# A change to a kernel

A Trainium2 kernel in Tile for eight cores. Each change is traced through the code before it is run; then its result is given, and at the end why.

## The inputs

From the reference program:

~~~python
kernel_name = 'mk_adaln_d1_jaxref_r4_1923bd'
~~~

The reference program's inputs, by name, type and shape, before any split over the cores:

~~~text
L0_attn_x: bfloat16 [2, 2048, 256]
L0_attn_Wq: bfloat16 [2, 128, 256]
L0_attn_Wk: bfloat16 [128, 256]
L0_attn_Wv: bfloat16 [128, 256]
L0_attn_Wo: bfloat16 [256, 256]
L0_ffn_Wg: bfloat16 [256, 8]
L0_ffn_bg: bfloat16 [8]
L0_ffn_Wt: bfloat16 [256, 1]
L0_ffn_bt: bfloat16 [1]
L0_ffn_W1: bfloat16 [8, 256, 1024]
L0_ffn_b1: bfloat16 [8, 1024]
L0_ffn_W2: bfloat16 [8, 1024, 256]
L0_ffn_b2: bfloat16 [8, 256]
L0_c: bfloat16 [2, 256]
L0_wmod: bfloat16 [256, 1536]
~~~

## The kernel

This version passes the check below.

~~~python
from contextlib import ExitStack
import numpy as np
import ml_dtypes
import concourse.bass as bass
from concourse import mybir
BF = mybir.dt.bfloat16
F32 = mybir.dt.float32
ACT = mybir.ActivationFunctionType
OP = mybir.AluOpType
AX = mybir.AxisListType
PSUM = bass.MemoryType.PSUM
NOSYNC = mybir.DependencyInfo(mybir.DependencyClass.NoSync, mybir.DependencyReason.DATA)
SYNC = mybir.DependencyInfo(mybir.DependencyClass.Sync, mybir.DependencyReason.DATA)
def input_shard_spec():
    return {"L0_attn_x": ("core_a", None, None), "L0_c": ("core_a", None)}
def _tables():
    hs = 128
    i = np.arange(hs // 2)
    theta = 10000.0 ** (-4.0 * i.astype(np.float32) / hs)
    tab = np.zeros((4, 128, 3, 512), np.float32)
    p = np.arange(128)
    for j in range(4):
        t = (512 * np.arange(4)[:, None] + 4 * p[None, :] + j).reshape(-1)
        ang = t[None, :].astype(np.float32) * theta[:, None].astype(np.float32)
        cos, sin = np.cos(ang), np.sin(ang)
        tab[j, 0::2, 0], tab[j, 1::2, 0] = cos, cos
        tab[j, 0::2, 1], tab[j, 1::2, 1] = -sin, sin
        for jp in range(4):
            tab[j, :, 2, jp * 128:(jp + 1) * 128] = (4 * p[:, None] + jp) <= (4 * p[None, :] + j)
    eye = np.eye(128, dtype=np.float32)
    swap = eye.reshape(128, 64, 2)[:, :, ::-1].reshape(128, 128)
    ident = np.concatenate([eye, swap], axis=1)
    bf = ml_dtypes.bfloat16
    return tab.reshape(4, 128, 1536).astype(bf), ident.astype(bf)
def kernel(tc, ins, outs):
    nc = tc.nc
    out = outs[0]
    x = ins["L0_attn_x"]
    tab_np, ident_np = _tables()
    tab_d = nc.inline_tensor(tab_np, name="ropemask")
    ident_d = nc.inline_tensor(ident_np, name="identswap")
    j = nc.sync.partition_id() % 4
    es = ExitStack()
    with es:
        cst = es.enter_context(tc.sbuf_pool(name="cst", bufs=1))
        sm = es.enter_context(tc.sbuf_pool(name="sm", bufs=2))
        ps = es.enter_context(tc.tile_pool(name="ps", bufs=1, space=PSUM))
        def big(name):
            return ps.tile([128, 4, 256], F32, name=name, tag="S", bufs=2)
        def mid(shape, dt, name):
            return ps.tile(shape, dt, name=name, tag="O", bufs=2)
        def misc(shape, dt, name):
            return ps.tile(shape, dt, name=name, tag="misc", bufs=2)
        es.enter_context(tc.manual_schedule())
        b4 = (nc.vector.partition_id() // 4) * 4
        nc.scalar.preload_act_table_set("natural_log_exp_and_others")
        cT = cst.tile([128, 2], BF, name="cT")
        ident = cst.tile([128, 256], BF, name="ident")
        wmod = cst.tile([128, 2, 1536], BF, name="wmod")
        wmv = ins["L0_wmod"].rearrange("(t p) n -> p t n", p=128)
        wq = cst.tile([128, 4, 256], BF, name="wq")
        xt = cst.tile([128, 4, 256], BF, name="xt")
        tab = cst.tile([128, 3, 512], BF, name="tab")
        wo = cst.tile([128, 2, 256], BF, name="wo")
        wgt = cst.tile([128, 2, 9], BF, name="wgt")
        bgt = cst.tile([1, 9], BF, name="bgt")
        b1r = cst.tile([64, 128], BF, name="b1r")
        b2t = cst.tile([8, 256], BF, name="b2t")
        xv = x[0].rearrange("(s p k) d -> p s k d", s=4, p=128, k=4)
        nc.scalar.dma_start(out=ident[:], in_=ident_d[:, :])
        nc.scalar.dma_start(out=wq[:, 2, :], in_=ins["L0_attn_Wk"][:, :])
        nc.scalar.dma_start(out=wq[:, 3, :], in_=ins["L0_attn_Wv"][:, :])
        for a in range(2):
            nc.sync.dma_start(out=xt[:, 2 * a:2 * a + 2, :],
                              in_=xv[:, 2 * a:2 * a + 2, bass.ds(j, 1), :].rearrange("p s k d -> p s (k d)"))
        nc.sync.dma_start(out=wmod[:, :, 0:512], in_=wmv[:, :, 0:512])
        nc.sync.dma_start(out=tab[:], in_=tab_d[bass.ds(j, 1), :, :].rearrange("o p n -> p (o n)"))
        nc.sync.dma_start(out=wmod[:, :, 512:1536], in_=wmv[:, :, 512:1536])
        nc.gpsimd.dma_start(out=cT[:], in_=ins["L0_c"].rearrange("o (t p) -> p (o t)", p=128))
        nc.gpsimd.dma_start(out=wq[:, 0:2, :], in_=ins["L0_attn_Wq"].rearrange("h k d -> k h d"))
        epst = cst.tile([128, 1], F32, name="epst")
        nc.vector.memset(epst[:], 1e-5)
        nhalf = cst.tile([128, 1], F32, name="nhalf")
        nc.gpsimd.memset(nhalf[:], -0.5)
        ones = cst.tile([128, 128], BF, name="ones")
        nc.gpsimd.memset(ones[:], 1.0)
        Vc = cst.tile([128, 4, 4, 130], BF, name="Vc")
        nc.gpsimd.memset(Vc[:, :, :, 128:129], 1.0)
        nc.gpsimd.dma_start(out=wgt[:, :, 0:8], in_=ins["L0_ffn_Wg"].rearrange("(t p) n -> p t n", p=128))
        nc.gpsimd.dma_start(out=wgt[:, :, 8:9], in_=ins["L0_ffn_Wt"].rearrange("(t p) n -> p t n", p=128))
        nc.gpsimd.dma_start(out=bgt[:, 0:8], in_=ins["L0_ffn_bg"].rearrange("(o e) -> o e", o=1))
        nc.gpsimd.dma_start(out=bgt[:, 8:9], in_=ins["L0_ffn_bt"].rearrange("(o e) -> o e", o=1))
        nc.gpsimd.dma_start(out=wo[:], in_=ins["L0_attn_Wo"].rearrange("(t p) n -> p t n", p=128))
        nc.gpsimd.dma_start(out=b1r[:], in_=ins["L0_ffn_b1"].rearrange("e (f p) -> (e f) p", p=128))
        nc.gpsimd.dma_start(out=b2t[:], in_=ins["L0_ffn_b2"][:, :])
        W1 = [cst.tile([128, 2, 1024], BF, name=f"w1_{e}") for e in range(8)]
        W2 = [cst.tile([128, 8, 256], BF, name=f"w2_{e}") for e in range(8)]
        def load_w1(e):
            return nc.sync.dma_start(out=W1[e][:], in_=ins["L0_ffn_W1"][e].rearrange("(t p) f -> p t f", p=128))
        def load_w2(e):
            return nc.sync.dma_start(out=W2[e][:], in_=ins["L0_ffn_W2"][e].rearrange("(t p) d -> p t d", p=128))
        idn = ident[:, 0:128]
        swp = ident[:, 128:256]
        Kc = cst.tile([128, 4, 4, 128], BF, name="Kc")
        qT = cst.tile([128, 4, 2, 128], BF, name="qT")
        kv = [cst.tile([128, 256], BF, name=f"kv{s}") for s in range(4)]
        evr = [cst.tile([128, 8, 256], BF, name=f"evr{s}") for s in range(4)]
        fin = [cst.tile([128, 8, 256], BF, name=f"fin{s}") for s in range(4)]
        res = [cst.tile([128, 256], BF, name=f"res{s}") for s in range(4)]
        x1 = cst.tile([128, 4, 256], F32, name="x1")
        h2T = [cst.tile([128, 2, 256], BF, name=f"h2T{a}") for a in range(2)]
        acc = cst.tile([128, 4, 256], F32, name="acc")
        cc = es.enter_context(tc.collective(
            replica_groups=[list(range(8))],
            shared_outs=[t[:] for t in evr] + [t[:] for t in fin], sems=8))
        ce = sm.tile([128, 2], F32, name="ce")
        nc.scalar.activation(ce[:], cT[:], ACT.Exp, scale=-1.0)
        nc.vector.tensor_scalar_add(ce[:], ce[:], 1.0)
        nc.vector.reciprocal(ce[:], ce[:])
        sc = cst.tile([128, 2], BF, name="sc")
        nc.vector.tensor_mul(sc[:], cT[:], ce[:])
        wT = cst.tile([128, 2, 7, 128], BF, name="wT")
        def transpose_w(ws, lo, dt):
            pw = ps.tile([128, 4, 128], BF, name="pw", tag="S", bufs=2)
            for i, w in enumerate(ws):
                nc.tensor.transpose(pw[:, i, :], wq[:, w if w < 4 else w - 4, dt * 128:(dt + 1) * 128], idn if w < 4 else swp)
            nc.scalar.copy(out=wT[:, dt, lo:lo + len(ws), :], in_=pw[:, 0:len(ws), :])
        for dt in range(2):
            transpose_w((2, 6, 3), 0, dt)
        modc = cst.tile([128, 12], F32, name="modc")
        def mod_cols(cols):
            pm = misc([128, 8], F32, "pm")
            for i, col in enumerate(cols):
                for t in range(2):
                    nc.tensor.matmul(pm[:, i:i + 1], lhsT=wmod[:, t, col:col + 128], rhs=sc[:, t:t + 1],
                                     start=(t == 0), stop=(t == 1))
            return pm
        mv = cst.tile([128, 4, 2], F32, name="mv")
        lv = cst.tile([128, 4], F32, name="lv")
        rstd = cst.tile([128, 4], F32, name="rstd")
        xn = cst.tile([128, 4, 256], BF, name="xn")
        hT = [cst.tile([128, 2, 256], BF, name=f"hT{a}") for a in range(2)]
        def rope_mm(wi, wsi, a, tag="S"):
            pk = ps.tile([128, 2, 256], F32, name="pk", tag=tag, bufs=2)
            for v, w in enumerate((wi, wsi)):
                for dt in range(2):
                    nc.tensor.matmul(pk[:, v, :], lhsT=wT[:, dt, w, :], rhs=hT[a][:, dt, :], start=(dt == 0), stop=(dt == 1))
            return pk
        def rope_mul(pk, a):
            ra = sm.tile([128, 256], BF, name="ra")
            rb = sm.tile([128, 256], BF, name="rb")
            nc.vector.tensor_mul(ra[:], pk[:, 0, :], tab[:, 0, a * 256:(a + 1) * 256])
            nc.vector.tensor_mul(rb[:], pk[:, 1, :], tab[:, 1, a * 256:(a + 1) * 256])
            return ra, rb
        sts = [None] * 4
        def ln_stats(s):
            sts[s] = sm.tile([128, 6], F32, name="st", bufs=4)
            nc.vector.bn_stats(out=sts[s][:], in_=xt[:, s, :])
        def ln_rstd(a):
            for s in (2 * a, 2 * a + 1):
                nc.vector.bn_aggr(out=mv[:, s, :], in_=sts[s][:])
            sl = slice(2 * a, 2 * a + 2)
            nc.scalar.activation(lv[:, sl], mv[:, sl, 1], ACT.Ln, bias=epst[:])
            nc.scalar.activation(rstd[:, sl], lv[:, sl], ACT.Exp, scale=-0.5)
        def ln_apply(a):
            for s in (2 * a, 2 * a + 1):
                nc.vector.tensor_scalar(out=xn[:, s, :], in0=xt[:, s, :], scalar1=mv[:, s, 0:1],
                                        scalar2=rstd[:, s:s + 1], op0=OP.subtract, op1=OP.mult)
        def h_transpose(a):
            pt = mid([128, 2, 256], BF, "pt")
            for i in range(2):
                for dt in range(2):
                    nc.tensor.transpose(pt[:, dt, i * 128:(i + 1) * 128], xn[:, 2 * a + i, dt * 128:(dt + 1) * 128], idn)
            return pt
        def h_evac(a, pt):
            nc.scalar.activation(hT[a][:, 0, :], pt[:, 0, :], ACT.Identity, bias=modc[:, 0:1], scale=modc[:, 2:3])
            nc.vector.tensor_scalar(out=hT[a][:, 1, :], in0=pt[:, 1, :], scalar1=modc[:, 3:4], scalar2=modc[:, 1:2],
                                    op0=OP.mult, op1=OP.add)
        def v_mm(a):
            pv = misc([128, 2, 128], F32, "pv")
            for i in range(2):
                for dt in range(2):
                    nc.tensor.matmul(pv[:, i, :], lhsT=hT[a][:, dt, i * 128:(i + 1) * 128], rhs=wT[:, dt, 2, :],
                                     start=(dt == 0), stop=(dt == 1))
            return pv
        triggers = []
        def send_kv(a, pk, pv):
            for i in range(2):
                nc.scalar.copy(out=kv[2 * a + i][:, 128:256], in_=pv[:, i, :])
            ra, rb = rope_mul(pk, a)
            for i in range(2):
                s = 2 * a + i
                nc.vector.tensor_add(kv[s][:, 0:128], ra[:, i * 128:(i + 1) * 128], rb[:, i * 128:(i + 1) * 128])
                inc = cc.remote_dma_broadcast_einops(evr[s][:], kv[s][:], remote_sem=cc.sems[s], repeat="R p f -> S p R f")
                triggers.append(cc.last_trigger)
                cc.wait_inc(cc.sems[s], inc, acquire=[evr[s][:]])
        def q_rope(a, h, pq):
            ra, rb = rope_mul(pq, a)
            nc.vector.tensor_add(qT[:, 2 * a:2 * a + 2, h, :], ra[:].rearrange("p (s t) -> p s t", s=2),
                                 rb[:].rearrange("p (s t) -> p s t", s=2))
        gt = cst.tile([128, 4], F32, name="gt")
        pmc = cst.tile([128, 8], F32, name="pmc")
        gu = cst.tile([128, 4], F32, name="gu")
        gc = cst.tile([128, 4], F32, name="gc")
        wog = cst.tile([128, 2, 256], BF, name="wog")
        dg = cst.tile([128, 2, 128], BF, name="dg")
        woT = cst.tile([128, 2, 256], BF, name="woT")
        gbb = cst.tile([128, 256], BF, name="gbb")
        b1T = cst.tile([128, 64], F32, name="b1T")
        def copy_kv(s):
            src = evr[s][:, bass.ds(b4, 4), :]
            nc.vector.tensor_copy(Kc[:, s], src[:, :, 0:128])
            nc.vector.tensor_copy(Vc[:, s, :, 0:128], src[:, :, 128:256])
        mk = tab[:, 2, :].rearrange("p (a t) -> p a t", a=4)
        def scores(s, g):
            pS = big("pS")
            for jp in range(4):
                nc.tensor.matmul(pS[:, jp, :], lhsT=Kc[:, g, jp, :], rhs=qT[:, s].rearrange("p h t -> p (h t)"),
                                 start=True, stop=True)
            P = sm.tile([128, 4, 2, 128], BF, name="P", bufs=4)
            nc.scalar.activation(P[:].rearrange("p a h t -> p a (h t)"), pS[:], ACT.Exp, scale=float(128 ** -0.5))
            return P
        ln_stats(0)
        ln_stats(1)
        ln_rstd(0)
        for dt in range(2):
            transpose_w((0, 1, 4, 5), 3, dt)
        ln_apply(0)
        pm = mod_cols((0, 128, 256, 384))
        pt = h_transpose(0)
        ln_stats(2)
        nc.vector.tensor_copy(modc[:, 0:2], pm[:, 0:2])
        nc.vector.tensor_scalar_add(modc[:, 2:4], pm[:, 2:4], 1.0)
        h_evac(0, pt)
        ln_stats(3)
        ln_rstd(1)
        pk = rope_mm(0, 1, 0)
        pv = v_mm(0)
        send_kv(0, pk, pv)
        pq = rope_mm(3, 5, 0)
        pm = mod_cols((768, 896, 1024, 1152, 512, 640, 1280, 1408))
        pb1 = misc([128, 64], BF, "pb1")
        nc.tensor.transpose(pb1[:], b1r[:], ident[0:64, 0:64])
        ln_apply(1)
        pt = h_transpose(1)
        nc.scalar.copy(out=pmc[:], in_=pm[:])
        nc.gpsimd.tensor_scalar_min(gu[:], pmc[:, 4:8], -0.25)
        nc.gpsimd.tensor_scalar_max(gt[:], pmc[:, 4:8], 0.25)
        nc.gpsimd.tensor_single_scalar(gc[:], pmc[:, 4:8], 0.0, op=OP.is_ge)
        nc.gpsimd.tensor_sub(gt[:], gt[:], gu[:])
        nc.gpsimd.tensor_mul(gt[:], gt[:], gc[:])
        nc.gpsimd.tensor_add(gc[:], gt[:], gu[:])
        nc.gpsimd.tensor_scalar_add(pmc[:, 2:4], pmc[:, 2:4], 1.0)
        q_rope(0, 0, pq)
        pq = rope_mm(4, 6, 0)
        h_evac(1, pt)
        q_rope(0, 1, pq)
        nc.scalar.copy(out=b1T[:], in_=pb1[:])
        for t in range(2):
            nc.scalar.mul(wog[:, t, :], wo[:, t, :], gc[:, t:t + 1])
        for t in range(2):
            nc.scalar.mul(dg[:, t, :], idn, gc[:, 2 + t:3 + t])
        pk = rope_mm(0, 1, 1)
        pv = v_mm(1)
        copy_kv(0)
        send_kv(1, pk, pv)
        po = misc([128, 2, 256], BF, "po")
        for h in range(2):
            for t in range(2):
                nc.tensor.transpose(po[:, h, t * 128:(t + 1) * 128], wog[:, t, h * 128:(h + 1) * 128], idn)
        nc.scalar.copy(out=woT[:], in_=po[:])
        pg = misc([128, 256], F32, "pg")
        for t in range(2):
            nc.tensor.matmul(pg[:, t * 128:(t + 1) * 128], lhsT=ones[:], rhs=dg[:, t, :], start=True, stop=True)
        nc.scalar.copy(out=gbb[:], in_=pg[:])
        pOs = {}
        units = [(s, g) for s in range(4) for g in range(s + 1)]
        Pt = {0: scores(*units[0])}
        pq = [rope_mm(3, 5, 1, "O")]
        copy_kv(1)
        Pt[1] = scores(*units[1])
        pq.append(rope_mm(4, 6, 1, "O"))
        for h in range(2):
            q_rope(1, h, pq[h])
        for e in range(8):
            for d in (load_w1(e), load_w2(e)):
                tc.add_manual_dep(d.ins, triggers[-1].ins.name, SYNC, reason="weights behind kv exchange")
        def mask(s, g, P):
            if g == s:
                for h in range(2):
                    nc.vector.tensor_mul(P[:, :, h, :], P[:, :, h, :], mk)
        def values(s, g, pO, P):
            for h in range(2):
                for jp in range(4):
                    nc.tensor.matmul(pO[:, h, 0:129], lhsT=P[:, jp, h, :], rhs=Vc[:, g, jp, 0:129],
                                     start=(g == 0 and jp == 0 and h == 0), stop=(g == s and jp == 3),
                                     skip_group_check=True)
        rl = cst.tile([128, 4, 2], F32, name="rl")
        def safe_count():
            ok = sm.tile([128, 8], F32, name="ok")
            okb = sm.tile([128, 8], BF, name="okb")
            rlf = rl[:].rearrange("p s h -> p (s h)")
            nc.vector.tensor_single_scalar(ok[:], rlf, 2.0 ** -60, op=OP.is_ge)
            nc.vector.scalar_tensor_tensor(out=okb[:], in0=rlf, scalar=2.0 ** 60, in1=ok[:], op0=OP.is_le, op1=OP.mult)
            yield
            pc = misc([128, 8], F32, "pc")
            nc.tensor.matmul(pc[:], lhsT=ones[:], rhs=okb[:], start=True, stop=True)
            nc.vector.tensor_reduce(out=cntf[:], in_=pc[:], axis=AX.X, op=OP.add)
            nc.vector.tensor_copy(cnt[:], cntf[:])
        cntf = cst.tile([128, 1], F32, name="cntf")
        cnt = cst.tile([128, 1], mybir.dt.int32, name="cnt")
        def attention_max(s):
            pO = mid([128, 2, 256], F32, "pO")
            P = [sm.tile([128, 4, 2, 128], BF, name="P", bufs=4) for _ in range(s + 1)]
            for h in range(2):
                gm = sm.tile([128, 5], F32, name="gm")
                src = []
                for g in range(s + 1):
                    if g % 2 == 0:
                        pS = big("pS")
                    view = pS[:].rearrange("p (a b) t -> p a (b t)", a=2)[:, g % 2, :]
                    nc.tensor.matmul(view, lhsT=qT[:, s, h, :], rhs=Kc[:, g].rearrange("p a t -> p (a t)"), start=True, stop=True)
                    if g == s:
                        sx = sm.tile([128, 512], F32, name="sx")
                        nc.vector.tensor_add(sx[:], view, mnat[:])
                        view = sx[:]
                    nc.vector.tensor_reduce(out=gm[:, g:g + 1], in_=view, axis=AX.X, op=OP.max)
                    src.append(view)
                nc.vector.tensor_reduce(out=gm[:, 4:5], in_=gm[:, 0:s + 1], axis=AX.X, op=OP.max)
                nc.vector.tensor_scalar_mul(gm[:, 4:5], gm[:, 4:5], -float(128 ** -0.5))
                for g in range(s + 1):
                    pn = sm.tile([128, 512], BF, name="pn")
                    nc.scalar.activation(pn[:], src[g], ACT.Exp, scale=float(128 ** -0.5), bias=gm[:, 4:5])
                    pT = mid([128, 4, 128], BF, "pT")
                    for jp in range(4):
                        nc.tensor.transpose(pT[:, jp, :], pn[:, jp * 128:(jp + 1) * 128], idn)
                    nc.vector.tensor_copy(P[g][:, :, h, :], pT[:])
            for g in range(s + 1):
                values(s, g, pO, P[g])
            return pO
        mnat = cst.tile([128, 512], F32, name="mnat")
        def redo_with_max():
            pT = mid([128, 4, 128], BF, "pT")
            for jp in range(4):
                nc.tensor.transpose(pT[:, jp, :], mk[:, jp, :], idn)
            nc.vector.tensor_scalar(out=mnat[:], in0=pT[:].rearrange("p a t -> p (a t)"), scalar1=-1.0, scalar2=1e30,
                                    op0=OP.add, op1=OP.mult)
            for s in range(4):
                for _ in post(s, attention_max(s)):
                    pass
            for a in range(2):
                for _ in router(a):
                    pass
            for e in range(8):
                for q in range(2):
                    layer1_chunk(0, e, q)
                layer2(0, e)
                if e == 0:
                    for _ in b2_term(0):
                        pass
            for q in range(2):
                layer1_chunk(1, 0, q, H1[1, 0])
        def post(s, pO):
            On = sm.tile([128, 2, 128], BF, name="On")
            nc.vector.reciprocal(rl[:, s, :], pO[:, :, 128])
            nc.vector.tensor_mul(On[:], pO[:, :, 0:128], rl[:, s, :].unsqueeze(2).to_broadcast([128, 2, 128]))
            yield
            yield
            pOT = misc([128, 256], BF, "pOT")
            for h in range(2):
                nc.tensor.transpose(pOT[:, h * 128:(h + 1) * 128], On[:, h, :], idn)
            OT = sm.tile([128, 256], BF, name="OT")
            nc.vector.tensor_copy(OT[:], pOT[:])
            yield
            py = misc([128, 256], F32, "py")
            for h in range(2):
                nc.tensor.matmul(py[:], lhsT=OT[:, h * 128:(h + 1) * 128], rhs=woT[:, h, :], start=(h == 0), stop=(h == 1))
            nc.vector.tensor_add(x1[:, s, :], py[:], xt[:, s, :])
            st = sm.tile([128, 6], F32, name="st", bufs=4)
            m2 = sm.tile([128, 2], F32, name="m2")
            rs2 = sm.tile([128, 1], F32, name="rs2")
            nc.vector.bn_stats(out=st[:], in_=x1[:, s, :])
            nc.vector.bn_aggr(out=m2[:], in_=st[:])
            nc.gpsimd.tensor_scalar_add(rs2[:], m2[:, 1:2], 1e-5)
            nc.gpsimd.tensor_tensor(rs2[:], rs2[:], nhalf[:, 0:1], op=OP.pow)
            yield
            yield
            xn2 = sm.tile([128, 256], BF, name="xn2")
            nc.vector.tensor_scalar(out=xn2[:], in0=x1[:, s, :], scalar1=m2[:, 0:1], scalar2=rs2[:],
                                    op0=OP.subtract, op1=OP.mult)
            yield
            ph = misc([128, 256], BF, "ph")
            for t in range(2):
                nc.tensor.transpose(ph[:, t * 128:(t + 1) * 128], xn2[:, t * 128:(t + 1) * 128], idn)
            hs = slice((s % 2) * 128, (s % 2 + 1) * 128)
            for t in range(2):
                nc.vector.tensor_scalar(out=h2T[s // 2][:, t, hs], in0=ph[:, t * 128:(t + 1) * 128],
                                        scalar1=pmc[:, 2 + t:3 + t], scalar2=pmc[:, t:1 + t],
                                        op0=OP.mult, op1=OP.add)
        ww = cst.tile([128, 4, 8], F32, name="ww")
        wwb = [cst.tile([128, 2, 8], BF, name=f"wwb{a}") for a in range(2)]
        def router(a):
            pl = misc([128, 2, 16], F32, "pl")
            for i in range(2):
                for t in range(2):
                    nc.tensor.matmul(pl[:, i, 0:9], lhsT=h2T[a][:, t, i * 128:(i + 1) * 128], rhs=wgt[:, t, :],
                                     start=(t == 0), stop=False)
                nc.tensor.matmul(pl[:, i, 0:9], lhsT=ones[0:1, :], rhs=bgt[:], start=False, stop=True)
            lg = sm.tile([128, 2, 9], F32, name="lg")
            mx = sm.tile([128, 2], F32, name="mx")
            nc.vector.tensor_reduce(out=mx[:], in_=pl[:, :, 0:8], axis=AX.X, op=OP.max)
            nc.vector.tensor_copy(lg[:, :, 8:9], pl[:, :, 8:9])
            nc.vector.tensor_tensor(lg[:, :, 0:8], pl[:, :, 0:8], mx[:].unsqueeze(2).to_broadcast([128, 2, 8]), op=OP.subtract)
            th = sm.tile([128, 2, 9], F32, name="th")
            nc.scalar.activation(th[:], lg[:], ACT.Tanh, scale=0.5)
            yield
            w = ww[:, 2 * a:2 * a + 2, :]
            ex = sm.tile([128, 2, 8], F32, name="ex")
            ssum = sm.tile([128, 2], F32, name="ssum")
            thr = sm.tile([128, 2], F32, name="thr")
            nc.vector.tensor_scalar(out=ex[:], in0=th[:, :, 0:8], scalar1=-1.0, scalar2=1.0, op0=OP.mult, op1=OP.add)
            nc.vector.tensor_scalar(out=thr[:], in0=th[:, :, 8], scalar1=0.0625, scalar2=0.0625, op0=OP.mult, op1=OP.add)
            nc.vector.reciprocal(ex[:], ex[:])
            nc.vector.scalar_tensor_tensor(out=ex[:], in0=th[:, :, 0:8], scalar=1.0, in1=ex[:], op0=OP.add, op1=OP.mult)
            nc.vector.tensor_reduce(out=ssum[:], in_=ex[:], axis=AX.X, op=OP.add)
            nc.vector.tensor_mul(thr[:], thr[:], ssum[:])
            nc.vector.tensor_sub(w, ex[:], thr[:].unsqueeze(2).to_broadcast([128, 2, 8]))
            nc.vector.tensor_scalar_max(w, w, 0.0)
            wsum = sm.tile([128, 2], F32, name="wsum")
            nc.vector.tensor_reduce(out=wsum[:], in_=w, axis=AX.X, op=OP.add)
            nc.vector.scalar_tensor_tensor(out=wsum[:], in0=wsum[:], scalar=0.0, in1=wsum[:], op0=OP.is_equal, op1=OP.add)
            nc.vector.reciprocal(wsum[:], wsum[:])
            nc.vector.tensor_mul(w, w, wsum[:].unsqueeze(2).to_broadcast([128, 2, 8]))
            nc.vector.tensor_copy(wwb[a][:], w)
        def b2_term(a):
            wwT = sm.tile([8, 256], BF, name="wwT")
            pwt = misc([8, 256], BF, "pwt")
            for i in range(2):
                nc.tensor.transpose(pwt[:, i * 128:(i + 1) * 128], wwb[a][:, i, :], idn)
            nc.vector.tensor_copy(wwT[:], pwt[:])
            yield
            for i in range(2):
                s = 2 * a + i
                pb = misc([128, 256], F32, "pb")
                nc.tensor.matmul(pb[:], lhsT=wwT[:, i * 128:(i + 1) * 128], rhs=b2t[:], start=True, stop=True)
                nc.vector.tensor_add(acc[:, s, :], pb[:], acc[:, s, :])
        active = []
        def advance(g):
            try:
                next(g)
            except StopIteration:
                active.remove(g)
        def step():
            for g in list(active):
                advance(g)
        H1 = {}
        def layer1_chunk(a, e, q, into=None):
            if into is not None:
                H1[a, e] = into
            elif q == 0:
                H1[a, e] = sm.tile([128, 8, 256], BF, name="h1", bufs=4)
            h1 = H1[a, e]
            p1 = big("p1")
            for f4 in range(4):
                f = q * 4 + f4
                for t in range(2):
                    nc.tensor.matmul(p1[:, f4, :], lhsT=W1[e][:, t, f * 128:(f + 1) * 128], rhs=h2T[a][:, t, :],
                                     start=(t == 0), stop=(t == 1))
            for f4 in range(4):
                f = q * 4 + f4
                nc.scalar.activation(h1[:, f, :], p1[:, f4, :], ACT.Gelu_apprx_tanh,
                                     bias=b1T[:, e * 8 + f:e * 8 + f + 1])
            step()
        def layer1(a, e):
            for q in range(2):
                layer1_chunk(a, e, q)
        def layer2(a, e, slots=(0, 1)):
            for i in slots:
                s = 2 * a + i
                p2 = mid([128, 256], F32, "p2")
                for f in range(8):
                    nc.tensor.matmul(p2[:], lhsT=H1[a, e][:, f, i * 128:(i + 1) * 128], rhs=W2[e][:, f, :],
                                     start=(f == 0), stop=(f == 7))
                if e == 0:
                    nc.vector.tensor_scalar_mul(acc[:, s, :], p2[:], ww[:, s, e:e + 1])
                    continue
                dst = acc[:, s, :] if e < 7 else res[s][:]
                nc.vector.scalar_tensor_tensor(out=dst, in0=p2[:], scalar=ww[:, s, e:e + 1], in1=acc[:, s, :],
                                               op0=OP.mult, op1=OP.add)
                if e == 6:
                    nc.vector.tensor_mul(acc[:, s, :], acc[:, s, :], gbb[:])
                    nc.vector.tensor_add(acc[:, s, :], acc[:, s, :], x1[:, s, :])
        def send_out(s):
            inc = cc.remote_dma_broadcast_einops(fin[s][:], res[s][:], remote_sem=cc.sems[4 + s],
                                                 repeat="R p f -> S p R f")
            cc.wait_inc(cc.sems[4 + s], inc, acquire=[fin[s][:]])
            nc.sync.dma_start(
                out=out[:, s * 512:(s + 1) * 512, :].rearrange("b (p k) d -> p b (k d)", k=4),
                in_=fin[s][:].rearrange("p (b k) d -> p b (k d)", b=2))
        def scale_w2(e):
            nc.vector.tensor_mul(W2[e][:], W2[e][:], gbb[:].unsqueeze(1).to_broadcast([128, 8, 256]))
        for u, (s, g) in enumerate(units):
            if u in (1, 2):
                copy_kv(u + 1)
            if u == 8:
                mask(*units[9], Pt[9])
            elif u < 8:
                mask(s, g, Pt[u])
            if u + 2 < len(units):
                Pt[u + 2] = scores(*units[u + 2])
            if u == 9:
                nc.scalar.preload_act_table_set("gelu_apprx_tanh_and_others")
                advance(active[0])
                r = router(0)
                next(r)
            step()
            if u == 9:
                active.append(r)
            if g == 0:
                pOs[s] = mid([128, 2, 256], F32, "pO")
            values(s, g, pOs[s], Pt.pop(u))
            if g == s:
                active.append(post(s, pOs[s]))
                next(active[-1])
        seq = [(a, e) for a in range(2) for e in range(8)]
        layer1_chunk(0, 0, 0)
        layer1_chunk(0, 0, 1)
        for n in range(1, 13):
            layer1(*seq[n])
            if n == 4:
                active.append(router(1))
                active.append(safe_count())
            layer2(*seq[n - 1])
            if seq[n - 1][1] == 0:
                active.append(b2_term(seq[n - 1][0]))
            if n == 8:
                assert not active
                safe = nc.values_load(cnt[0:1, 0:1], min_val=0, max_val=1024)
                with tc.If(safe < 1024):
                    redo_with_max()
                send_out(0)
                send_out(1)
            if n == 5:
                scale_w2(7)
        layer1(1, 5)
        layer2(1, 4, (0,))
        layer1(1, 6)
        layer2(1, 5, (0,))
        layer1(1, 7)
        layer2(1, 6, (0,))
        layer2(1, 7, (0,))
        send_out(2)
        for e in (4, 5, 6, 7):
            layer2(1, e, (1,))
        send_out(3)
~~~

## The check

Each version is built for the chip and then run in the instruction-level simulator with its race detector on. The run must end, and the outputs must be finite and agree with the reference within bounds. A version can fail by a data race, a semaphore race, a deadlock, NaN or inf, wrong values, a read of memory that it has not written, or a refusal by the build. The simulator fills memory that was never written with NaN and refuses most reads of bytes that still belong to an earlier tile. Tile gives a tile its slot at its first write; tiles of one tag take their slots in the order in which the code first writes them, while other ready work may be reordered; a deadlock over slots is found when the kernel is built.

## Change 1, to the kernel above

~~~diff
--- before.py
+++ after.py
@@ -65,7 +65,8 @@
         wgt = cst.tile([128, 2, 9], BF, name="wgt")
         bgt = cst.tile([1, 9], BF, name="bgt")
         b1r = cst.tile([64, 128], BF, name="b1r")
-        b2t = cst.tile([8, 256], BF, name="b2t")
+        b2b = cst.tile([128, 8, 256], BF, name="b2b")
+        b2s = cst.tile([128, 4, 256], F32, name="b2s")
         xv = x[0].rearrange("(s p k) d -> p s k d", s=4, p=128, k=4)
         nc.scalar.dma_start(out=ident[:], in_=ident_d[:, :])
         nc.scalar.dma_start(out=wq[:, 2, :], in_=ins["L0_attn_Wk"][:, :])
@@ -80,6 +81,8 @@
         nc.gpsimd.dma_start(out=wq[:, 0:2, :], in_=ins["L0_attn_Wq"].rearrange("h k d -> k h d"))
         epst = cst.tile([128, 1], F32, name="epst")
         nc.vector.memset(epst[:], 1e-5)
+        eshift = cst.tile([128, 1], F32, name="eshift")
+        nc.gpsimd.memset(eshift[:], -30.0)
         nhalf = cst.tile([128, 1], F32, name="nhalf")
         nc.gpsimd.memset(nhalf[:], -0.5)
         ones = cst.tile([128, 128], BF, name="ones")
@@ -92,7 +95,6 @@
         nc.gpsimd.dma_start(out=bgt[:, 8:9], in_=ins["L0_ffn_bt"].rearrange("(o e) -> o e", o=1))
         nc.gpsimd.dma_start(out=wo[:], in_=ins["L0_attn_Wo"].rearrange("(t p) n -> p t n", p=128))
         nc.gpsimd.dma_start(out=b1r[:], in_=ins["L0_ffn_b1"].rearrange("e (f p) -> (e f) p", p=128))
-        nc.gpsimd.dma_start(out=b2t[:], in_=ins["L0_ffn_b2"][:, :])
         W1 = [cst.tile([128, 2, 1024], BF, name=f"w1_{e}") for e in range(8)]
         W2 = [cst.tile([128, 8, 256], BF, name=f"w2_{e}") for e in range(8)]
         def load_w1(e):
@@ -218,7 +220,7 @@
                 nc.tensor.matmul(pS[:, jp, :], lhsT=Kc[:, g, jp, :], rhs=qT[:, s].rearrange("p h t -> p (h t)"),
                                  start=True, stop=True)
             P = sm.tile([128, 4, 2, 128], BF, name="P", bufs=4)
-            nc.scalar.activation(P[:].rearrange("p a h t -> p a (h t)"), pS[:], ACT.Exp, scale=float(128 ** -0.5))
+            nc.scalar.activation(P[:].rearrange("p a h t -> p a (h t)"), pS[:], ACT.Exp, scale=float(128 ** -0.5), bias=eshift[:])
             return P
         ln_stats(0)
         ln_stats(1)
@@ -285,6 +287,9 @@
         for e in range(8):
             for d in (load_w1(e), load_w2(e)):
                 tc.add_manual_dep(d.ins, triggers[-1].ins.name, SYNC, reason="weights behind kv exchange")
+            if e == 3:
+                nc.sync.dma_start(out=b2b[:].rearrange("p e d -> p (e d)"),
+                                  in_=ins["L0_ffn_b2"].rearrange("e d -> (e d)").partition_broadcast(128))
         def mask(s, g, P):
             if g == s:
                 for h in range(2):
@@ -300,8 +305,8 @@
             ok = sm.tile([128, 8], F32, name="ok")
             okb = sm.tile([128, 8], BF, name="okb")
             rlf = rl[:].rearrange("p s h -> p (s h)")
-            nc.vector.tensor_single_scalar(ok[:], rlf, 2.0 ** -60, op=OP.is_ge)
-            nc.vector.scalar_tensor_tensor(out=okb[:], in0=rlf, scalar=2.0 ** 60, in1=ok[:], op0=OP.is_le, op1=OP.mult)
+            nc.vector.tensor_single_scalar(ok[:], rlf, 2.0 ** -100, op=OP.is_ge)
+            nc.vector.scalar_tensor_tensor(out=okb[:], in0=rlf, scalar=2.0 ** 100, in1=ok[:], op0=OP.is_le, op1=OP.mult)
             yield
             pc = misc([128, 8], F32, "pc")
             nc.tensor.matmul(pc[:], lhsT=ones[:], rhs=okb[:], start=True, stop=True)
@@ -351,21 +356,15 @@
             for a in range(2):
                 for _ in router(a):
                     pass
-            for e in range(8):
-                for q in range(2):
-                    layer1_chunk(0, e, q)
-                layer2(0, e)
-                if e == 0:
-                    for _ in b2_term(0):
-                        pass
-            for q in range(2):
-                layer1_chunk(1, 0, q, H1[1, 0])
         def post(s, pO):
             On = sm.tile([128, 2, 128], BF, name="On")
             nc.vector.reciprocal(rl[:, s, :], pO[:, :, 128])
             nc.vector.tensor_mul(On[:], pO[:, :, 0:128], rl[:, s, :].unsqueeze(2).to_broadcast([128, 2, 128]))
             yield
             yield
+            if s == 3:
+                yield
+                yield
             pOT = misc([128, 256], BF, "pOT")
             for h in range(2):
                 nc.tensor.transpose(pOT[:, h * 128:(h + 1) * 128], On[:, h, :], idn)
@@ -398,7 +397,6 @@
                                         scalar1=pmc[:, 2 + t:3 + t], scalar2=pmc[:, t:1 + t],
                                         op0=OP.mult, op1=OP.add)
         ww = cst.tile([128, 4, 8], F32, name="ww")
-        wwb = [cst.tile([128, 2, 8], BF, name=f"wwb{a}") for a in range(2)]
         def router(a):
             pl = misc([128, 2, 16], F32, "pl")
             for i in range(2):
@@ -431,19 +429,14 @@
             nc.vector.scalar_tensor_tensor(out=wsum[:], in0=wsum[:], scalar=0.0, in1=wsum[:], op0=OP.is_equal, op1=OP.add)
             nc.vector.reciprocal(wsum[:], wsum[:])
             nc.vector.tensor_mul(w, w, wsum[:].unsqueeze(2).to_broadcast([128, 2, 8]))
-            nc.vector.tensor_copy(wwb[a][:], w)
-        def b2_term(a):
-            wwT = sm.tile([8, 256], BF, name="wwT")
-            pwt = misc([8, 256], BF, "pwt")
+        def b2_sum(a):
             for i in range(2):
-                nc.tensor.transpose(pwt[:, i * 128:(i + 1) * 128], wwb[a][:, i, :], idn)
-            nc.vector.tensor_copy(wwT[:], pwt[:])
-            yield
-            for i in range(2):
-                s = 2 * a + i
-                pb = misc([128, 256], F32, "pb")
-                nc.tensor.matmul(pb[:], lhsT=wwT[:, i * 128:(i + 1) * 128], rhs=b2t[:], start=True, stop=True)
-                nc.vector.tensor_add(acc[:, s, :], pb[:], acc[:, s, :])
+                t = 2 * a + i
+                prod = sm.tile([128, 8, 256], F32, name="prod", bufs=1)
+                nc.gpsimd.tensor_mul(prod[:], b2b[:], ww[:, t, :].unsqueeze(2).to_broadcast([128, 8, 256]))
+                nc.gpsimd.tensor_add(prod[:, 0:4], prod[:, 0:4], prod[:, 4:8])
+                nc.gpsimd.tensor_add(prod[:, 0:2], prod[:, 0:2], prod[:, 2:4])
+                nc.gpsimd.tensor_add(b2s[:, t, :], prod[:, 0], prod[:, 1])
         active = []
         def advance(g):
             try:
@@ -454,11 +447,12 @@
             for g in list(active):
                 advance(g)
         H1 = {}
+        b2_at = (6, 6, 6, 2)
         def layer1_chunk(a, e, q, into=None):
             if into is not None:
                 H1[a, e] = into
             elif q == 0:
-                H1[a, e] = sm.tile([128, 8, 256], BF, name="h1", bufs=4)
+                H1[a, e] = sm.tile([128, 8, 256], BF, name="h1", bufs=5)
             h1 = H1[a, e]
             p1 = big("p1")
             for f4 in range(4):
@@ -481,15 +475,12 @@
                 for f in range(8):
                     nc.tensor.matmul(p2[:], lhsT=H1[a, e][:, f, i * 128:(i + 1) * 128], rhs=W2[e][:, f, :],
                                      start=(f == 0), stop=(f == 7))
-                if e == 0:
-                    nc.vector.tensor_scalar_mul(acc[:, s, :], p2[:], ww[:, s, e:e + 1])
-                    continue
+                src = x1 if e == 0 else acc
                 dst = acc[:, s, :] if e < 7 else res[s][:]
-                nc.vector.scalar_tensor_tensor(out=dst, in0=p2[:], scalar=ww[:, s, e:e + 1], in1=acc[:, s, :],
+                nc.vector.scalar_tensor_tensor(out=dst, in0=p2[:], scalar=ww[:, s, e:e + 1], in1=src[:, s, :],
                                                op0=OP.mult, op1=OP.add)
-                if e == 6:
-                    nc.vector.tensor_mul(acc[:, s, :], acc[:, s, :], gbb[:])
-                    nc.vector.tensor_add(acc[:, s, :], acc[:, s, :], x1[:, s, :])
+                if e == b2_at[s]:
+                    nc.vector.tensor_add(acc[:, s, :], acc[:, s, :], b2s[:, s, :])
         def send_out(s):
             inc = cc.remote_dma_broadcast_einops(fin[s][:], res[s][:], remote_sem=cc.sems[4 + s],
                                                  repeat="R p f -> S p R f")
@@ -497,8 +488,8 @@
             nc.sync.dma_start(
                 out=out[:, s * 512:(s + 1) * 512, :].rearrange("b (p k) d -> p b (k d)", k=4),
                 in_=fin[s][:].rearrange("p (b k) d -> p b (k d)", b=2))
-        def scale_w2(e):
-            nc.vector.tensor_mul(W2[e][:], W2[e][:], gbb[:].unsqueeze(1).to_broadcast([128, 8, 256]))
+        def scale_gate(w):
+            nc.gpsimd.tensor_mul(w[:], w[:], gbb[:].unsqueeze(1).to_broadcast([128, 8, 256]))
         for u, (s, g) in enumerate(units):
             if u in (1, 2):
                 copy_kv(u + 1)
@@ -519,37 +510,53 @@
             if g == 0:
                 pOs[s] = mid([128, 2, 256], F32, "pO")
             values(s, g, pOs[s], Pt.pop(u))
+            if u == 6:
+                scale_gate(W2[0])
             if g == s:
                 active.append(post(s, pOs[s]))
                 next(active[-1])
         seq = [(a, e) for a in range(2) for e in range(8)]
-        layer1_chunk(0, 0, 0)
-        layer1_chunk(0, 0, 1)
-        for n in range(1, 13):
-            layer1(*seq[n])
-            if n == 4:
-                active.append(router(1))
-                active.append(safe_count())
-            layer2(*seq[n - 1])
-            if seq[n - 1][1] == 0:
-                active.append(b2_term(seq[n - 1][0]))
-            if n == 8:
-                assert not active
-                safe = nc.values_load(cnt[0:1, 0:1], min_val=0, max_val=1024)
-                with tc.If(safe < 1024):
-                    redo_with_max()
-                send_out(0)
-                send_out(1)
-            if n == 5:
-                scale_w2(7)
-        layer1(1, 5)
-        layer2(1, 4, (0,))
-        layer1(1, 6)
-        layer2(1, 5, (0,))
-        layer1(1, 7)
-        layer2(1, 6, (0,))
-        layer2(1, 7, (0,))
-        send_out(2)
-        for e in (4, 5, 6, 7):
-            layer2(1, e, (1,))
-        send_out(3)
+        def ffn_steps(lo, hi, fast):
+            for n in range(lo, hi):
+                layer1(*seq[n])
+                if n == 0:
+                    continue
+                if n == 4 and fast:
+                    active.append(router(1))
+                    active.append(safe_count())
+                layer2(*seq[n - 1])
+                if n == 3:
+                    b2_sum(0)
+                if n == 7:
+                    b2_sum(1)
+        def ffn_rest(lo):
+            ffn_steps(lo, 9, False)
+            send_out(0)
+            send_out(1)
+            ffn_steps(9, 12, False)
+            layer1(1, 4)
+            layer2(1, 3, (0,))
+            layer1(1, 5)
+            layer2(1, 4, (0,))
+            layer1(1, 6)
+            layer2(1, 5, (0,))
+            layer1(1, 7)
+            layer2(1, 6, (0,))
+            layer2(1, 7, (0,))
+            send_out(2)
+            for e in (3, 4, 5, 6, 7):
+                layer2(1, e, (1,))
+            send_out(3)
+        for w in W2[1:] + [b2b]:
+            scale_gate(w)
+        ffn_steps(0, 8, True)
+        assert not active
+        pending = dict(H1)
+        safe = nc.values_load(cnt[0:1, 0:1], min_val=0, max_val=1024)
+        with tc.If(safe < 1024, preferred_fallthrough_block=False) as cmp:
+            redo_with_max()
+            ffn_rest(0)
+        with cmp.Else():
+            H1.clear()
+            H1.update(pending)
+            ffn_rest(8)
~~~

### Trace

1. The hunks, in order.
 - `b2t` goes. `b2b` [128,8,256] BF (4096 bytes a partition) and `b2s` [128,4,256] F32 (4096) arrive, and the old DMA to `b2t` goes.
 - `eshift` (-30.0) becomes the bias of the Exp in `scores`.
 - `b2b` is loaded by a partition broadcast after the e=3 weight loads.
 - The bounds of `safe_count` go to 2^-100 and 2^100.
 - `redo_with_max` loses its FFN part.
 - `post(3)` gains two yields.
 - `wwb` and `b2_term` go. `b2_sum` on GpSimd arrives, with a new tag `prod` (bufs=1, 8192 bytes).
 - `h1` goes from 4 to 5 slots.
 - `layer2` starts from `x1` and adds `b2s` at e = 6,6,6,2.
 - `scale_w2` becomes `scale_gate` over all W2 tiles and `b2b`.
 - The tail moves into `If` and `Else`, sends included.

2. Space. Does SBUF still fit? Bytes per partition are taken with 32-byte rounding.
 - `cst`, first part: inputs and small weights up to `b1r` 15232, `b2b`+`b2s` 8192, three scalars 96, `ones` 256, `Vc` 4160, W1 and W2 65536, `Kc`+`qT`+`kv` 8192, `evr`+`fin` 32768, `res` 2048. This gives 136480.
 - `cst`, the rest: `x1`, `h2T`, `acc` 10240, `sc` 32, `wT` 3584, `modc`/`mv`/`lv`/`rstd` 160, `xn`+`hT` 4096, four small gates 128, `wog`/`dg`/`woT`/`gbb`/`b1T` 3328, `rl`/`cntf`/`cnt` 96, `mnat` 2048, `ww` 128. The total is 160320.
 - `sm`: `h1` 20480, `P` 8192, `prod` 8192, `sx` 4096, `pn` 2048, `ra`/`rb` 2048, `On`/`OT`/`xn2` 3072, small ones about 1280. The total is about 49408.
 - The sum is 209728 against about 208 KiB, the usable size the Trainium skill's SBUF page gives. It fits with about 3,100 to spare. A sixth `h1` slot would not.

3. `eshift`. Is it written before use, and does the shift change softmax? `nc.gpsimd.memset(eshift[:], -30.0)` precedes all scores. Numerator and denominator (column 128 of `Vc`) both scale by e^-30, and `reciprocal` cancels it. For moderate scores the sum is near 2^-33, so `rl` is near 2^33, inside the widened bounds. bf16 has fp32's exponent range. Closed.

4. Algebra of the gate. Before: x1 + gate·(sum of w·p2 + w·b2). Now W2[e] and `b2b` are each multiplied by `gbb` once: W2[0] at u=6, then `for w in W2[1:] + [b2b]`. With `src = x1 if e == 0 else acc`, the final `res` is the same expression. The scaling stands before the `If`, so the redo path does not scale twice. `gbb` and the loads are issued earlier in the code, and Tile tracks them. Closed.

5. `b2_sum` operands. `prod`, `b2b`, `ww` and `b2s` are all SBUF, so GpSimd's lack of a PSUM port does not matter. The halving adds 8→4→2→1 end in `prod[:, 0]` + `prod[:, 1]`. The in-place adds write exactly the input they read, with no partial overlap. Only free-dimension data of the same partitions is read, so no Q7 core reads another core's output. Closed.

6. Is `ww` written first?
 - Router(0) starts at u=9 and finishes in `step()` of the first chunk, and `b2_sum(0)` comes at n=3.
 - `post(3)` starts at u=9 (first yield). Chunks (0,0,0) to (0,3,0) reach yields 2 to 8, and (0,3,1) ends it. At n=4 `router(1)` is appended, so `h2T[1]` is complete.
 - At n=5 the two chunks finish `router(1)` and `safe_count`, so `assert not active` holds and `b2_sum(1)` at n=7 finds `ww`.
 - For s=3 the addition at e=2 is n=11, after n=7. For s=0 it is e=6, issued at n=7, after n=3. Closed.

7. Slots of `h1` in the fast part. At n=1 tiles (0,0) and (0,1) live, then (0,0) is finished by `layer2`. At n=7 (0,6) and (0,7) live. `layer2(0,6)` ends one. After `ffn_steps(0, 8, True)` one tile, (0,7), is written and not yet read: `pending = dict(H1)` keeps it for the `Else`, where `ffn_rest(8)` calls `layer2(0,7)`. One of five slots is held.

8. Slots of `h1` in the `If`. `ffn_rest(0)` makes sixteen new tiles, since `layer1` passes no `into`.
 - Early trips hold two tiles.
 - From `layer1(1, 4)` on, only `layer2(..., (0,))` is issued, so half 1 of every tile stays unread until `for e in (3, 4, 5, 6, 7): layer2(1, e, (1,))`.
 - Live: (1,3),(1,4) after `layer1(1,4)`; three after (1,5); four after (1,6); `layer1(1,7)` needs a fifth while (1,3) to (1,6) are still held.
 - With the pending (0,7) that is six tiles for `bufs=5`.

9. Is (0,7) free inside the `If`? A Tile release depends on all accessors of the tile. Its reader is the matmul of `layer2(0,7)` in the `Else`, which follows the whole `If` block, and a conditional block is scheduled as one unit. `H1.clear()` and the overwriting of `H1[0, 7]` in the `If` are only Python dictionary actions and release nothing.
 - The first write of (1,7) then waits for a release that cannot come before the block ends, and the block cannot end without that write.
 - The other possible exits are closed too. (1,3) is freed only by `layer2(1,3,(1,))`, whose output goes into `acc[:,3]`. That matmul could be moved ahead by a free scheduler only where it is ready and not held behind others. It uses the `mid` tag "O", whose tiles take slots in code order: the `p2` tiles of `layer2(1,6,(0,))` and `layer2(1,7,(0,))` come before it, and these need (1,7). So it cannot run early.

10. The same count in the `Else`. (0,7) is read at n=8 and afterwards five tiles (1,3) to (1,7) are live. If the release of (0,7) is placed in the `Else`, five slots just suffice. If it is placed after the conditional, this branch also needs six. The former passing text kept one pending tile, (1,0), over its `If`, but its redo held at most two others of four slots, so the question did not arise there.

11. Sends in both branches. `cc.sems[4..7]` now have two send and two `wait_inc` sites each, of which one runs. How `wait_inc` counts over exclusive branches is not in the printed lines, so no finding rests on it. The two branches issue the same four broadcasts, so cores taking different branches still match.

12. Weighing. Arithmetic, space, first writes and GpSimd operands close. The fault met first is the slot cycle on `h1`: six live tiles in the `If` against five slots, found at build. The remaining doubt is whether the builder treats (0,7) as dead on entry to the `If`, which the lines do not show. The forecast is a deadlock over slots.

Verdict before the run: it deadlocks (chance of passing: 30 in 100).

### Result

The version deadlocked.

~~~text
concourse.bass_interp.DeadlockException: Deadlock detected!
Tile h1_2372 (needed by I-2382, InstActivation from kernel.py::465) is waiting for a slot of tag 'h1' (without tag= or offset=, a tile's tag is its name) of pool 'sm' (bufs=5); all of that tag's slots are held by h1_1098, h1_2213, h1_2261, h1_2298, h1_2335.
If the tiles on a line above must be live at the same time, raise bufs= for their tag or give some of them another tag.
Core 0, ins I-2383, InstActivation from kernel.py::465 deadlocked waiting for instruction I-2382, InstActivation from kernel.py::465 to start in instruction I-2383
Core 0, ins I-2384, InstActivation from kernel.py::465 deadlocked waiting for instruction I-2383, InstActivation from kernel.py::465 to start in instruction I-2384
Core 0, ins I-2397, InstActivation from kernel.py::465 deadlocked waiting 
~~~

## Trying a fix

Steps 8 and 9 found this: `h1_2372` is likely tile (1,7) of the `If`, `h1_1098` the pending (0,7), and the other four holders (1,3) to (1,6), against `bufs=5`. Writing (1,7) into the pending tile saves the sixth slot in both arms, covering step 10.

~~~diff
--- before.py
+++ after.py
@@ -541,5 +541,6 @@
             layer1(1, 6)
             layer2(1, 5, (0,))
-            layer1(1, 7)
+            for q in range(2):
+                layer1_chunk(1, 7, q, pending[0, 7])
             layer2(1, 6, (0,))
             layer2(1, 7, (0,))
~~~

At the peak each arm now holds (1,3) to (1,6) and the pending tile, which is five slots wherever its release stands. The `Else` reads (0,7) at n=8 before (1,7) overwrites it, and the `If` recomputes (0,7) in a tile of its own. SBUF use is unchanged. The risk is the tracking of one tile over exclusive arms, or a fault in the sends or the gate that the deadlock hid. Passing is likelier than not. Chance of passing: 77 in 100.

The patched version passed the check.

The run confirms that the `h1` deadlock is gone and that no other fault shows; the patched version was not run on a chip. The patch cures the fault for the check. It gives up little: in the `Else`, (1,7) must wait for the reads of (0,7), which already stand at n=8. No part of the change is lost. Each core takes one arm in a run, and the printed lines do not show which, so the pass shows that both arms build but checks the values only of the arms that were taken.

## Why change 1 failed

The deciding rule is that Tile releases a slot only after all accessors of its tile, and rebinding a Python dictionary is none of them. It comes from Tile's release per tile, as step 9 states. Before the change, the redo read each of its own tiles whole right after writing it, and it rewrote the pending (1,0) through `into`, so four slots were enough.

On a chip. The build stops while the instructions are being ordered, so no program exists and nothing reaches a chip.

The trace in hindsight. Steps 8 and 9 decided it, and their count of six against five holds. The space sum in step 2 also recounts, so raising `bufs` to six was closed.

One clause of step 9 is false: of the two `p2` tiles it names, only that of `layer2(1,7,(0,))` needs (1,7), while that of `layer2(1,6,(0,))` reads (1,6). The conclusion stands, because the `p2` of `layer2(1,7,(0,))` alone comes before that of `layer2(1,3,(1,))`. With scores near zero, step 3's 2^-33 fits only rows with more than about a thousand keys; a row with one key sums near 2^-43, which is still inside the bounds.

The first result settles the doubt left in step 12: (0,7) is held inside the `If`. The numbers in the message fit this reading: 48 lies between `h1_2213` and `h1_2261`, and 37 between each later pair. Counting tiles and instructions, `layer1` with one half of `layer2` makes 27 + 10 = 37, and the trip at n=11 makes 27 + 20 and one `b2s` addition, 48. Step 10's question, where the release of (0,7) falls, stays open, because the patched version needs five slots either way. Step 11 left the counting of `wait_inc` open and rested nothing on it; the patched version keeps the same sends in both arms and passes.

To carry over. When work is moved into `If` and `Else` arms, count each tag's live tiles inside each arm and add every tile written before the branch that is also accessed in any arm. Rebinding a Python dictionary frees none of them.
